# A change to a kernel

A Trainium2 kernel in raw Bass. Each change is traced through the code before it is run; then its result is given, and at the end why.

## The inputs

From the reference program:

~~~python
kernel_name = 'mk_hybrid_d2_jaxref_r8_2f08df'
~~~

The reference program's inputs, by name, type and shape:

~~~text
L0_attn_a_hidden_states: float32 [1, 1024, 256]
L0_attn_a_Wq: float32 [256, 256]
L0_attn_a_bq: float32 [256]
L0_attn_a_Wk: float32 [256, 256]
L0_attn_a_bk: float32 [256]
L0_attn_a_Wv: float32 [256, 256]
L0_attn_a_bv: float32 [256]
L0_attn_a_Wo: float32 [256, 256]
L0_attn_a_bo: float32 [256]
L0_attn_a_truth_gate: float32 [1]
L0_attn_a_balance_gate: float32 [1]
L0_attn_a_order_gate: float32 [1]
L0_attn_a_justice_gate: float32 [1]
L0_attn_a_harmony_gate: float32 [1]
L0_attn_b_Wq: float32 [256, 192]
L0_attn_b_Wk: float32 [256, 192]
L0_attn_b_Wv: float32 [256, 384]
L0_attn_b_Wa: float32 [256, 6]
L0_attn_b_Wb: float32 [256, 6]
L0_attn_b_Wg: float32 [256, 384]
L0_attn_b_Wo: float32 [384, 256]
L0_attn_b_conv_wq: float32 [192, 4]
L0_attn_b_conv_wk: float32 [192, 4]
L0_attn_b_conv_wv: float32 [384, 4]
L0_attn_b_A_log: float32 [6]
L0_attn_b_dt_bias: float32 [6]
L0_attn_b_norm_weight: float32 [64]
L0_ffn_W_up: float32 [1024, 256]
L0_ffn_W_gate: float32 [1024, 256]
L0_ffn_W_down: float32 [256, 1024]
L1_attn_a_key: float32 [2, 256, 256]
L1_attn_a_value: float32 [2, 256, 256]
L1_attn_a_Wqkv: float32 [768, 256]
L1_attn_a_Wproj: float32 [256, 256]
L1_attn_a_bproj: float32 [256]
L1_attn_b_Wqd: float32 [256, 64]
L1_attn_b_Wqu: float32 [64, 256]
L1_attn_b_Wqr: float32 [64, 1024]
L1_attn_b_Wkvd: float32 [256, 64]
L1_attn_b_Wku: float32 [64, 256]
L1_attn_b_Wvu: float32 [64, 256]
L1_attn_b_Wkr: float32 [256, 64]
L1_attn_b_Wo: float32 [256, 256]
L1_ffn_gate_w: float32 [8, 256]
L1_ffn_w_up: float32 [704, 256]
L1_ffn_w_gate: float32 [704, 256]
L1_ffn_w_down: float32 [256, 704]
L1_ffn_up_A: float32 [8, 16, 256]
L1_ffn_up_B: float32 [8, 704, 16]
L1_ffn_gate_A: float32 [8, 16, 256]
L1_ffn_gate_B: float32 [8, 704, 16]
L1_ffn_down_A: float32 [8, 16, 704]
L1_ffn_down_B: float32 [8, 256, 16]
~~~

## The kernel

This version passes the check below. Parts that the changes do not touch are left out, as marked.

~~~python
from contextlib import ExitStack
import numpy as np
import concourse.bass as bass
from concourse import mybir
F32 = mybir.dt.float32
BF16 = mybir.dt.bfloat16
U32 = mybir.dt.uint32
ALU = mybir.AluOpType
ACT = mybir.ActivationFunctionType
AX = mybir.AxisListType
P = 128
S = 1024
# ... lines 13 to 16 left out
NH2 = S // HALF
# ... lines 18 to 37 left out
        self.psum = self.ps("psum", [P, 8, HALF], F32)
# ... lines 39 to 55 left out
class Norm:
    PAIRS, BEHIND = NT // 2, 3
    def __init__(self, core, tag, scope, room=None):
        self.core, sem = core, lambda n: core.sem(f"{tag}_next_{n}")
# ... lines 60 to 65 left out
        core = self.core
# ... lines 67 to 76 left out
        core, two = self.core, slice(2 * p, 2 * p + 2)
# ... lines 78 to 85 left out
    def act(self, act):
        core = self.core
        def take(p):
            act.wait_ge(self.turned, p + 1)
            act.activation(core.XNT[:, :, 2 * p * P:(2 * p + 2) * P],
                           core.psum[:, p, :].rearrange("p (f n) -> p f n", f=KT), ACT.Copy).then_inc(self.taken, 1)
# ... lines 92 to 156 left out
class Ternary:
    HEADS_EACH, FROM = HEADS // 3, 1
    def __init__(self, core, sources, scope):
        self.core, self.sources = core, sources
# ... lines 161 to 165 left out
        core, n = self.core, KT * DE // SLICES
# ... lines 167 to 171 left out
        self.half = core.sb("half_scales", [P, 2], F32, scope)
# ... lines 173 to 193 left out
    def pool(self, pool):
# ... lines 195 to 199 left out
        for i, signs in enumerate((self.ups, self.gates, self.downs)):
# ... lines 201 to 220 left out
def ternary_ffn(nc, core, tag, weights, loads):
    scale, ups, gates, downs = weights.scale, weights.ups, weights.gates, weights.downs
    X, XNT, psum = core.X, core.XNT, core.psum
# ... lines 224 to 227 left out
    with ExitStack() as tmp:
# ... lines 229 to 237 left out
        with nc.Block() as block:
# ... lines 239 to 242 left out
            def _(pe):
                for u, (e, half) in enumerate(units):
# ... lines 245 to 249 left out
                    for j, w in enumerate((ups, gates)):
# ... lines 251 to 267 left out
            def _(act):
                for half in range(NH2):
                    for k in range(KT):
                        act.activation(XP[:, 0, k, cols(half)], XNT[:, k, cols(half)], ACT.Copy).then_inc(x_high, 1)
                    for k in range(KT):
                        act.wait_ge(x_rest, half * KT + k + 1)
                        act.activation(XP[:, 1, k, cols(half)], xr[:, k, cols(half)], ACT.Copy).then_inc(x_mid, 1)
                for u in range(len(units) + 2):
# ... lines 276 to 281 left out
                    if 1 <= u <= len(units):
                        e, half = units[u - 1]
                        act.wait_ge(hid, u)
                        act.activation(HP[:, 0, e, cols(half)], h32[:, (u - 1) % 2, :], ACT.Copy).then_inc(h_high, 1)
                    if u >= 2:
                        e, half = units[u - 2]
                        act.wait_ge(h_rest, u - 1)
                        act.activation(HP[:, 1, e, cols(half)], hr[:, u % 2, :], ACT.Copy).then_inc(h_mid, 1)
# ... lines 290 to 332 left out
def attention_heads(nc, core, tag, causal, V, O, q_max, k_max, keys, queries, shift_row, exp_kw,
                    shift_dt, mask=None, head_loads=None, prep=None, rope=None, aside=None):
    psum, ident = core.psum, core.ident
# ... lines 336 to 357 left out
    in_ring = {item: i for i, item in enumerate(ring)}
# ... lines 359 to 363 left out
    with ExitStack() as tmp:
# ... lines 365 to 380 left out
        with nc.Block() as block:
# ... lines 382 to 399 left out
            def _(pe):
# ... lines 401 to 404 left out
                def max_scores(m):
# ... lines 406 to 408 left out
                    for i, (a, b) in enumerate(pieces(qt)):
# ... lines 410 to 489 left out
            def _(dve):
                def row_max(m):
                    h, qt = m // NT, m % NT
                    for i, (a, b) in enumerate(pieces(qt)):
# ... lines 494 to 566 left out
            def _(act):
                def keep_out(h):
# ... lines 569 to 571 left out
                    act.activation(oT[:, h % 2, :], psum[:, PVB, 0:D], ACT.Copy).then_inc(o_kept, 1)
# ... lines 573 to 611 left out
def attention16(nc, core, tag, early, wv_d, wo_d, biases, gates, pos_d, next_loads, aside=None):
    X, XNT, psum, ident = core.X, core.XNT, core.psum, core.ident
    sem = lambda n: core.sem(f"{tag}_{n}")
    wq, wk, first_loaded, _ = early
    with ExitStack() as tmp:
# ... lines 617 to 619 left out
        with ExitStack() as tmp2:
# ... lines 621 to 636 left out
            hi, r1, mid, lo = (sem(n) for n in ("high", "rest", "middle", "low"))
# ... lines 638 to 642 left out
            def loads(sp):
                if gates is not None:
                    sp.dma_start(bqk[:].rearrange("p w k -> p (w k)"), biases["bqk"]).then_inc(gates_loaded, 16)
                    for i, name in enumerate(("justice", "order")):
# ... lines 647 to 653 left out
            class Prep:
# ... lines 655 to 689 left out
                def act(act):
                    def keep_full(n, half):
                        which, f = ORDER[n] // 2, ORDER[n] % 2
                        act.wait_ge(qk_ready, NH2 * n + half + 1)
                        if n >= 2:
                            act.wait_ge(r1, n - 1)
                            act.wait_ge(hi, n - 1)
# ... lines 697 to 701 left out
                    def high(n):
                        act.wait_ge(full_done, NH2 * (n + 1))
                        act.activation(parts[:, ORDER[n], 0, :], full[:, n % 2, :], ACT.Copy).then_inc(hi, 1)
                    def middle(n):
                        act.wait_ge(r1, n + 1)
                        act.activation(parts[:, ORDER[n], 1, :], rest[:, n % 2, :], ACT.Copy).then_inc(mid, 1)
                    def keep_v(t):
                        act.wait_ge(v_ready, 2 * (t // 2) + 2)
                        act.activation(V[:, t, :, 0:HD], psum[:, 4 + t // 2, (t % 2) * D:(t % 2 + 1) * D].rearrange(
                            "p (h d) -> p h d", d=HD), ACT.Copy,
# ... lines 712 to 733 left out
                def split(eng, n):
                    eng.wait_ge(hi, n + 1)
                    if n >= 2:
                        eng.wait_ge(lo, n - 1)
# ... lines 738 to 741 left out
                def split_low(eng, n):
                    eng.wait_ge(mid, n + 1)
                    eng.tensor_tensor(parts[:, ORDER[n], 2, :], rest[:, n % 2, :], parts[:, ORDER[n], 1, :],
                                      ALU.subtract).then_inc(lo, 1)
# ... lines 746 to 775 left out
            class Stacks:
                @staticmethod
                def stack(sp, h):
# ... lines 779 to 787 left out
                    sp.wait_ge(hi, n + 1)
                    copies(QS, f, 0, ROWS_012, 3)
                    sp.wait_ge(hi, n + 2)
# ... lines 791 to 795 left out
                    sp.wait_ge(lo, n + 1)
                    copies(QS, f, 2, ROWS_0, 1)
                    sp.wait_ge(lo, n + 2)
# ... lines 799 to 821 left out
def project_out(nc, core, tag, O, wo, next_loads, tiles=KT, OT=None, xn=None):
    X, psum, ident = core.X, core.psum, core.ident
    turned, kept, ready, added = (core.sem(f"{tag}_{n}") for n in ("o_turned", "o_features", "proj", "added"))
    with ExitStack() as tmp:
        OT = core.sb("attended_features", [P, tiles, S], F32, tmp) if OT is None else OT
        norm = Norm(core, tag, tmp, xn)
        with nc.Block() as block:
# ... lines 829 to 852 left out
            def _(act):
                for n in range(NH2 * tiles):
                    half, f = n // tiles, n % tiles
                    act.wait_ge(turned, n + 1)
                    act.activation(OT[:, f, half * HALF:(half + 1) * HALF], psum[:, n % 4, :],
                                   ACT.Copy).then_inc(kept, 1)
# ... lines 859 to 866 left out
GH, GK, GV = 6, 32, 64
# ... lines 868 to 877 left out
NBT = 3
CB = GH * (S // P) // NBT
# ... lines 880 to 895 left out
def gated_delta(nc, core, tag, d, early):
    def keep_busy(pe, bank_of, n):
        for _ in range(n):
            pe.matmul(psum[:, bank_of, :], ident[:], XNT[:, 0, 0:HALF], start=True, stop=True)
    X, XNT, psum, ident = core.X, core.XNT, core.psum, core.ident
    sem = lambda n: core.sem(f"{tag}_{n}")
    with ExitStack() as tmp:
# ... lines 903 to 915 left out
        with ExitStack() as mid_scope:
# ... lines 917 to 926 left out
            group = lambda q: slice(q * T32, (q + 1) * T32)
# ... lines 928 to 931 left out
            def compact_diagonals(act, pair):
                n, s = slot_of(2 * NT * pair)
                for q in range(4):
                    act.activation(AD[n][group(q), s:s + 2 * NT, :], EA[group(q), 2 * NT * pair:2 * NT * (pair + 1), group(q)],
                                   ACT.Copy).then_inc(compact[n], 1)
# ... lines 937 to 979 left out
            with ExitStack() as tmp2:
# ... lines 981 to 984 left out
                with ExitStack() as tmp3:
# ... lines 986 to 1001 left out
                    with nc.Block() as block:
# ... lines 1003 to 1056 left out
                        def _(act):
# ... lines 1058 to 1061 left out
                            for f in range(NF + 1):
# ... lines 1063 to 1065 left out
                                if f < NF:
                                    act.wait_ge(proj, f + 1)
                                    act.activation(Y[:, f, :], psum[:, 2 * (f % 2):2 * (f % 2) + 2, :
                                                                    ].rearrange("p a n -> p (a n)"),
                                                   ACT.Copy, scale=cw[:, f, TAPS - 1:TAPS]).then_inc(tapped, 1)
                                for t in GATES[f]:
                                    gate(t)
                                if f >= 1:
                                    for half in range(NH2):
# ... lines 1075 to 1080 left out
                                        act.activation(YT[:, 4 * half:4 * half + 4, (f - 1) * P:f * P],
                                                       psum[:, 4 + n % 2, :].rearrange("p (t n) -> p t n", t=4),
                                                       ACT.Copy).then_inc(kept, 1)
# ... lines 1084 to 1112 left out
                with ExitStack() as tmp3:
# ... lines 1114 to 1122 left out
                    with nc.Block() as block:
# ... lines 1124 to 1137 left out
                        def _(pe):
# ... lines 1139 to 1145 left out
                            keep_busy(pe, 7, 5)
                        @block.scalar
                        def _(act):
# ... lines 1149 to 1160 left out
                            act.activation(GT[:], psum[0:NT * GH, 2, 0:P], ACT.Copy).then_inc(gt_kept, 1)
# ... lines 1162 to 1208 left out
            with ExitStack() as tmp2:
# ... lines 1210 to 1224 left out
                with nc.Block() as block:
                    @block.gpsimd
                    def _(pool):
                        pool.memset(AD[1][:, GCH[1]:, :], 0.0)
                        for n, b in enumerate(blocks):
# ... lines 1230 to 1233 left out
                        for i, (o, src, f, w) in enumerate(((QE, QE, fk[:, 1], GK), (KBE[:], KD, fk[:, 3], GK))):
# ... lines 1235 to 1239 left out
                    def _(pe):
# ... lines 1241 to 1252 left out
                        def p_and_a(n):
# ... lines 1254 to 1259 left out
                            if n in (0, 2, 4):
                                keep_busy(pe, 2 + 2 * (n % 3), 1)
# ... lines 1262 to 1269 left out
                        for n in range(EACH):
                            if n == 2:
                                keep_busy(pe, 2, 1)
# ... lines 1273 to 1276 left out
                    def _(act):
                        def keep(n):
# ... lines 1279 to 1281 left out
                            act.activation(o[0:w, f, half * HALF:(half + 1) * HALF], psum[0:w, n % 2, :],
                                           ACT.Copy).then_inc(kept[0], 1)
# ... lines 1284 to 1294 left out
                            keep(4 + 2 * i)
                            decays(2 * i + 2)
                            if i == len(blocks) // 2 - 2:
                                keep(4 + 2 * i + 2)
                            decays(2 * i + 3)
                            if i in (2, 4):
                                act.wait_ge(a_done, 2 * i)
                                compact_diagonals(act, i // 2 - 1)
                    @block.vector
                    def _(dve):
                        four = lambda a: a.rearrange("p (a j) n -> p a j n", a=2)
                        def keep(n):
                            o, i, f, half = turns[n]
                            w = P if f == 0 else QKW - P
                            dve.wait_ge(turned, n + 1)
                            dve.tensor_copy(o[0:w, f, half * HALF:(half + 1) * HALF], psum[0:w, n % 2, :]
                                            ).then_inc(kept[1], 1)
                        def products(n):
                            c = of(blocks[n])
                            dve.wait_ge(e_exp, n + 1)
                            dve.wait_ge(pa_in, n + 1)
                            dve.tensor_tensor(four(PT[:, c]), slot(n)[:, :, :, 0], four(EA[:, c]), ALU.mult).then_inc(p_done, 1)
                            dve.wait_ge(p_done, n + 1)
                            dve.scalar_tensor_tensor(four(EA[:, c]), slot(n)[:, :, :, 1], -1.0, four(EA[:, c]),
                                                     ALU.mult, ALU.mult).then_inc(a_done, 1)
                        keep(1)
                        keep(3)
                        products(0)
                        keep(5)
                        products(1)
                        for i in range(len(blocks) // 2 - 1):
                            products(2 * i + 2)
                            keep(7 + 2 * i)
                            products(2 * i + 3)
            norm_scope.close()
            TT = core.sb("t_inverse_transposed", [P, GH * NT, P], F32, mid_scope)
            nWT = core.sb("minus_w_features", [P, 2, S], F32, mid_scope)
            with ExitStack() as tmp2:
                sb2 = lambda n, shape, dt=F32: core.sb(n, shape, dt, tmp2)
                T64 = sb2("t_first_half", [P, GH * NT, P // 2])
                X32 = sb2("a_times_t", [P, NBT, CB, T32])
                zeroed, kept_busy = sem("zeroed"), 4
                x16_in, x16_kept, y16_in, t32_done = (sem(n) for n in ("x16_in", "x16_kept", "y16_in", "t32_done"))
                columns_placed = sem("t_columns_placed")
                rows_placed, joined, y64_kept = ([sem(f"{n}_{b}") for b in range(NBT)] for n in
                                                 ("t_rows_placed", "other_blocks_joined", "y64_kept"))
                x_in, x_kept, y_in, w_in, w_kept = (sem(n) for n in ("x_in", "x_kept", "y_in", "w_in", "w_kept"))
                x64_in, x64_kept, y64_in = (sem(n) for n in ("x64_in", "x64_kept", "y64_in"))
                joined_first = sem("first_blocks_joined")
                W_OF = ((range(0, 4), P), (range(4, GH), QKW - P))
                chunks = lambda b: range(b * CB, (b + 1) * CB)
                blk = lambda b: slice(b * CB, (b + 1) * CB)
                bank = lambda b, i: psum[:, 2 * (b % BANKS) + i, 0:CB * T32].rearrange("p (c n) -> p c n", n=T32)
                last_half = lambda a, half: a[:, 2 * CB:].rearrange("p (h t) n -> p h t n", t=NT)[:, :, 4 * half:4 * half + 4]
                last_bank = lambda half: psum[:, 4 + half, :].rearrange("p (h t n) -> p h t n", t=4, n=P // 2)
                half_bank = lambda b: psum[:, 2 * (b % BANKS):2 * (b % BANKS) + 2, :].rearrange("p a (c n) -> p (a c) n", n=P // 2)[:, 0:CB]
                lo, hi = slice(0, P // 2), slice(P // 2, P)
                BANKS = 3
                def t_rows(q, c):
                    n, s = slot_of(c)
                    return AD[n][group(q), s, :]
                def t_columns(q, c):
                    n, s = slot_of(c)
                    return MA[n][group(q), s, :]
                X16 = lambda b: X32[:, b].rearrange("p c n -> p (c n)")
                sixteen = lambda a: a.rearrange("p (c n) -> p c n", n=T16)
                def keep_x16(act, b):
                    act.wait_ge(x16_in, b + 1)
                    act.activation(X16(b)[:, 0:CB * T16], psum[:, 2 * b, 0:CB * T16], ACT.Copy).then_inc(x16_kept, 1)
                def add_y16(dve, b):
                    n, s = slot_of(b * CB)
                    dve.wait_ge(y16_in, b + 1)
                    o = AD[n][:, s:s + CB, 0:T16]
                    dve.scalar_tensor_tensor(o, sixteen(psum[:, 2 * b + 1, 0:CB * T16]), high_half[:, 0:1], o,
                                             ALU.mult, ALU.add).then_inc(t32_done, 1)
                def place_rows(copy, b, **kw):
                    n, s = slot_of(b * CB)
                    for q in (0, 1):
                        copy(T64[group(q), blk(b), group(q)], AD[n][group(q), s:s + CB, :], **kw).then_inc(rows_placed[b], 1)
                def place_columns(copy, b, **kw):
# ... lines 1375 to 1382 stand in the diff
                with nc.Block() as block:
                    @block.tensor
                    def _(pe):
                        def w_features(f, half):
                            for b in (range(2), (2,))[f]:
                                pe.wait_ge(y64_kept[b], half + 1 if f else 1)
                                pe.wait_ge(joined[b], 2)
                                pe.wait_ge(columns_placed, 4 * b + 4)
                            if f:
                                pe.wait_ge(w_kept, half + 1)
                            for j in range(4):
                                t = 4 * half + j
                                for h in W_OF[f][0]:
                                    last = pe.matmul(psum[32 * (h % 4):32 * (h % 4) + 32, 6 + half, j * P:(j + 1) * P],
                                                     KBE[:, t, h, :], TT[:, h * NT + t, :], start=True, stop=True)
                            last.then_inc(w_in, 1)
                        def x16(b):
                            pe.wait_ge(t_turned[slot_of(b * CB)[0]], 1)
                            for i, c in enumerate(chunks(b)):
                                for q in range(4):
                                    last = pe.matmul(psum[group(q), 2 * b, i * T16:(i + 1) * T16], EA[group(q), c, group(q)],
                                                     t_rows(q, c)[:, 0:T16], start=True, stop=True)
                            last.then_inc(x16_in, 1)
                        def y16(b):
                            pe.wait_ge(t_turned[slot_of(b * CB)[0]], 2)
                            pe.wait_ge(x16_kept, b + 1)
                            for i, c in enumerate(chunks(b)):
                                for q in range(4):
                                    last = pe.matmul(psum[group(q), 2 * b + 1, i * T16:(i + 1) * T16], t_columns(q, c),
                                                     X16(b)[group(q), i * T16:(i + 1) * T16], start=True, stop=True)
                            last.then_inc(y16_in, 1)
                        def x32(b):
                            pe.wait_ge(t32_done, b + 1)
                            for i, c in enumerate(chunks(b)):
                                for q in (0, 2):
                                    last = pe.matmul(bank(b, 0)[group(q + 1), i], EA[group(q), c, group(q + 1)],
                                                     t_rows(q, c), start=True, stop=True)
                            last.then_inc(x_in, 1)
                        def y32(b):
# ... lines 1422 to 1430 stand in the diff
                            last.then_inc(y_in, 1)
                        def x64_waits(b):
                            pe.wait_ge(zeroed, 4)
                            pe.wait_ge(rows_placed[b], 2)
                            pe.wait_ge(joined_first, b + 1)
                            pe.wait_ge(joined[b], 2)
                        def x64(b, i):
                            c = b * CB + i
                            last = pe.matmul(half_bank(b)[hi, i], EA[lo, c, hi], T64[lo, c], start=True, stop=True)
                            if i == CB - 1:
                                last.then_inc(x64_in, 1)
                        def x64_last(half, i):
                            c = 2 * CB + NT * (i // 4) + 4 * half + i % 4
                            last = pe.matmul(last_bank(half)[hi, i // 4, i % 4], EA[lo, c, hi], T64[lo, c],
                                             start=True, stop=True)
                            if i == CB // 2 - 1:
                                last.then_inc(x64_in, 1)
                        def y64_waits(b):
                            pe.wait_ge(x64_kept, b + 1)
                            pe.wait_ge(columns_placed, 4 * min(b, 2) + 4)
                        def y64(b, i):
                            c = b * CB + i
                            last = pe.matmul(half_bank(b)[lo, i], T64[hi, c], TT[hi, c, hi], start=True, stop=True)
                            if i == CB - 1:
                                last.then_inc(y64_in, 1)
                        def y64_last(half, i):
                            c = 2 * CB + NT * (i // 4) + 4 * half + i % 4
                            last = pe.matmul(last_bank(half)[lo, i // 4, i % 4], T64[hi, c], TT[hi, c, hi],
                                             start=True, stop=True)
                            if i == CB // 2 - 1:
# ... lines 1461 to 1497 stand in the diff
                    @block.scalar
                    def _(act):
                        def keep_w(f, half):
                            w = W_OF[f][1]
                            act.wait_ge(w_in, NH2 * f + half + 1)
                            act.activation(nWT[0:w, f, half * HALF:(half + 1) * HALF], psum[0:w, 6 + half, :],
                                           ACT.Copy, scale=-1.0).then_inc(w_kept, 1)
                        def keep_x32(b):
                            act.wait_ge(x_in, b + 1)
                            for q in (1, 3):
                                act.activation(X32[group(q), b], bank(b, 0)[group(q)], ACT.Copy).then_inc(x_kept, 1)
                        def keep_x64(b):
                            act.wait_ge(x64_in, b + 1)
                            act.activation(T64[hi, blk(b)], half_bank(b)[hi], ACT.Copy).then_inc(x64_kept, 1)
                        copy = dict(func=ACT.Copy)
                        compact_diagonals(act, 2)
                        for o in (T64[group(0), :, group(1)], TT[group(1), :, group(0)], TT[group(3), :, group(2)],
                                  TT[hi, :, lo]):
                            rows, _, n = o.shape
                            act.activation(o, core.ones_sq[P - rows:, 0:n].unsqueeze(1).broadcast_to([rows, GH * NT, n]),
                                           ACT.Copy, scale=0.0).then_inc(zeroed, 1)
                        for b in range(2):
                            keep_x16(act, b)
                        for b in range(2):
# ... lines 1522 to 1548 stand in the diff
                        substitute(dve, 0, range(T16 - 1))
                        turn_t_blocks(dve, 0)
                        dve.wait_ge(compact[1], 4)
                        lay_a_blocks(dve, 1)
                        substitute(dve, 1, range(0, 6))
                        add_y16(dve, 0)
                        substitute(dve, 1, range(6, 11))
                        add_y16(dve, 1)
                        dve.wait_ge(t32_done, 2)
                        turn_rows(dve, 0)
# ... lines 1559 to 1575 stand in the diff
            O = core.sb("delta_out", [P, NT, VWD], F32, mid_scope)
            wo = core.sb("delta_wo", [P, 3, D], F32, mid_scope)
            with ExitStack() as tmp2:
                sb2 = lambda n, shape, dt=F32: core.sb(n, shape, dt, tmp2)
                St = sb2("state", [P, 2, GV])
                SD = EA.rearrange("p c n -> p (c n)")[:, 0:16 * GV].rearrange("p (a f h n) -> p a f h n", a=2, f=2, h=4)
                own = sb2("own_block", [P, 4, GV])
                U = sb2("u", [P, 2, VWD])
                spare = EA.rearrange("p c n -> p (c n)")[:, 16 * GV:]
                sq = spare[:, 0:2 * VWD].rearrange("p (a n) -> p a n", a=2)
                ms, rr = (spare[:, a:a + NT * GH].rearrange("p (t h) -> p t h", h=GH)
                          for a in (2 * VWD, 2 * VWD + NT * GH))
                squared, summed, ms_done, rooted, rr_done, scaled = (sem(n) for n in (
                    "o_squared", "o_square_sums", "o_mean_squares", "o_rms", "o_inverse_rms", "o_normed"))
                s0, u_in, u_kept, s_in, s_done, o_in, o_kept = (sem(n) for n in
                    ("state_zeroed", "u_in", "u_kept", "s_in", "s_done", "o_in", "o_kept"))
                blocked, own_in = sem("state_blocked"), sem("own_loaded")
                WID = ((P, 4), (QKW - P, 2))
                with nc.Block() as block:
                    @block.sync
                    def _(sp):
                        sp.dma_start(own[:].rearrange("p a n -> p (a n)"), d["own"]).then_inc(own_in, 16)
                        sp.dma_start(wo[:], d["wo"].rearrange("(k p) n -> p k n", p=P)).then_inc(wload, 16)
                        sp.wait_ge(wload, 16)
                    @block.tensor
                    def _(pe):
                        def by_state(o, lhsT, t):
                            for f, (w, nh) in enumerate(WID):
                                last = pe.matmul(o[:, f * 4 * GV:(f * 4 + nh) * GV], lhsT[0:w, f, t * P:(t + 1) * P],
                                                 SD[0:w, t % 2, f, 0:nh, :].rearrange("p a n -> p (a n)"),
                                                 start=False, stop=(f == 1), skip_group_check=True)
                            return last
                        def u_from_v(t):
                            if t >= 2:
                                pe.wait_ge(u_kept, t - 1)
                            for h in range(GH):
                                pe.matmul(psum[:, t % 2, h * GV:(h + 1) * GV], TT[:, h * NT + t, :], BV[:, t, h, :],
                                          start=(h == 0), stop=False, skip_group_check=True)
                        u_from_v(0)
                        keep_busy(pe, 7, 1)
                        for t in range(NT):
                            pe.wait_ge(blocked, 2 * t + 2)
                            by_state(psum[:, t % 2, 0:VWD], nWT, t).then_inc(u_in, 1)
                            if t + 1 < NT:
                                u_from_v(t + 1)
                            pe.wait_ge(u_kept, t + 1)
                            for h in range(GH):
                                rows = slice(32 * (h % 4), 32 * (h % 4) + 32)
                                last = pe.matmul(psum[rows, 4 + t % 2, (h // 4) * GV:(h // 4 + 1) * GV], KD[:, t, h, :],
                                                 U[:, t % 2, h * GV:(h + 1) * GV], start=True, stop=True)
                            last.then_inc(s_in, 1)
                            if t >= 2:
                                pe.wait_ge(o_kept, t - 1)
                            for h in range(GH):
                                pe.matmul(psum[:, 2 + t % 2, h * GV:(h + 1) * GV], PT[:, h * NT + t, :],
                                          U[:, t % 2, h * GV:(h + 1) * GV], start=(h == 0), stop=False,
                                          skip_group_check=True)
                            by_state(psum[:, 2 + t % 2, 0:VWD], QET, t).then_inc(o_in, 1)
                    @block.vector
                    def _(dve):
                        def mean_squares(t):
                            dve.wait_ge(squared, t + 1)
                            dve.reduce_sum(ms[:, t], sq[:, t % 2].rearrange("p (h c) -> p h c", c=GV), AX.X).then_inc(summed, 1)
                            dve.wait_ge(summed, t + 1)
                            dve.tensor_scalar(ms[:, t], ms[:, t], 1.0 / GV, RMS_EPS, ALU.mult, ALU.add).then_inc(ms_done, 1)
                        def norm_and_gate(t):
                            by_head = O[:, t].rearrange("p (h c) -> p h c", c=GV)
                            dve.wait_ge(rooted, t + 1)
                            dve.reciprocal(rr[:, t], ms[:, t]).then_inc(rr_done, 1)
                            dve.wait_ge(rr_done, t + 1)
                            dve.wait_ge(o_kept, t + 1)
                            dve.tensor_tensor(by_head, by_head, rr[:, t].unsqueeze(2).broadcast_to([P, GH, GV]),
                                              ALU.mult).then_inc(scaled, 1)
                            dve.wait_ge(scaled, t + 1)
                            dve.tensor_tensor(O[:, t], O[:, t], SG[:, t], ALU.mult)
                        dve.memset(St[:], 0.0).then_inc(s0, 1)
                        dve.memset(SD[:], 0.0).then_inc(blocked, 2)
                        dve.wait_ge(s0, 1)
                        dve.wait_ge(blocked, 2)
                        for t in range(NT):
# ... lines 1656 to 1665 left out
                            for f, (w, nh) in enumerate(WID):
# ... lines 1667 to 1674 left out
                            for f, (w, nh) in enumerate(WID):
# ... lines 1676 to 1682 left out
                    def _(act):
                        for t in range(NT):
# ... lines 1685 to 1688 left out
                            act.activation(O[:, t, :], psum[:, 2 + t % 2, 0:VWD], ACT.Copy).then_inc(o_kept, 1)
                            act.wait_ge(ms_done, t + 1)
                            act.activation(ms[:, t], ms[:, t], ACT.Sqrt).then_inc(rooted, 1)
            project_out(nc, core, tag, O, wo, None, tiles=3,
                        OT=PT[:].rearrange("p c n -> p (c n)")[:, 0:3 * S].rearrange("p (f n) -> p f n", f=3),
                        xn=TT[:].rearrange("p c n -> p (c n)")[:, 0:NT * D].rearrange("p (t n) -> p t n", t=NT))
NX = 8
RANK = 16
TOPK = 2
# ... lines 1698 to 1727 left out
def routed_ffn(nc, core, tag, w, router_loaded, loaded, all_loaded, next_loads, out_dram=None):
    X, XNT, psum, ident = core.X, core.XNT, core.psum, core.ident
    sem = lambda n: core.sem(f"{tag}_{n}")
    with ExitStack() as tmp:
        sb = lambda n, shape, dt=F32: core.sb(n, shape, dt, tmp)
        MASK = sb("expert_mask", [P, TOPK, S])
        CB = sb("weight_rows", [P, TOPK, S])
# ... lines 1735 to 1737 left out
        with ExitStack() as tmp2:
# ... lines 1739 to 1763 left out
            at = {s: i for i, s in enumerate(steps)}
            with nc.Block() as block:
                @block.tensor
                def _(pe):
                    def lora_in(half):
                        for j, wa in enumerate(("upA", "gtA")):
# ... lines 1770 to 1776 left out
                    def base(p):
                        for j, wb in enumerate(("up", "gt")):
# ... lines 1779 to 1809 left out
                    for p, k in steps:
# ... lines 1811 to 1825 left out
                        for j, wl in enumerate(("upB", "gtB")):
# ... lines 1827 to 1831 left out
                def _(pool):
                    pool.wait_ge(pmax, 1)
                    pool.partition_all_reduce(gm[:], pm[:], P, bass.bass_isa.ReduceOp.max).then_inc(gmax, 1)
                    for p, (half, f) in enumerate(pairs):
# ... lines 1836 to 1840 left out
                def _(act):
# ... lines 1842 to 1844 left out
                    for o in (MASK, CB):
                        for k in range(TOPK):
                            for half in range(NH2):
                                act.wait_ge(turned, n + 1)
                                act.activation(o[:, k, half * HALF:(half + 1) * HALF], psum[:, 4 + n % 2, :],
                                               ACT.Copy).then_inc(kept, 1)
                                n += 1
                    for i, (p, k) in enumerate(steps):
# ... lines 1853 to 1857 left out
                def _(dve):
# ... lines 1859 to 1892 left out
                    def lora_masked(half):
                        cols = slice(half * HALF, (half + 1) * HALF)
                        for j in range(2):
                            dve.wait_ge(z_in, 2 * half + j + 1)
                            for k, m in enumerate((MASK[:, 0, cols], MD[:, cols])):
# ... lines 1898 to 1904 left out
                    for i, (p, k) in enumerate(steps):
                        half, f = pairs[p]
                        dve.wait_ge(up_in, 2 * i + 2)
                        for rows, _, cols in tiles(p):
                            last = dve.tensor_tensor(gc[rows, i % 2, :], psum[rows, 2 * (p % BUF) + 1, :], CB[rows, k, cols],
# ... lines 1910 to 1917 left out
        with ExitStack() as tmp2:
# ... lines 1919 to 1921 left out
            with nc.Block() as block:
# ... lines 1923 to 1964 left out
                def _(dve):
                    for half in range(NH2):
                        cols = slice(half * HALF, (half + 1) * HALF)
                        for k, o in enumerate((DL, d1)):
# ... lines 1969 to 1994 left out
def latent_attention(nc, core, tag, d, early, next_loads):
    X, XNT, psum, ident = core.X, core.XNT, core.psum, core.ident
# ... lines 1997 to 1999 left out
    with ExitStack() as tmp:
# ... lines 2001 to 2003 left out
        with ExitStack() as tmpA:
# ... lines 2005 to 2037 left out
            class Prep:
# ... lines 2039 to 2082 left out
                def act(act):
                    for half in range(NH2):
                        act.wait_ge(l_in, half + 1)
                        act.activation(L[:, cols(half)], psum[:, half, :], ACT.Copy).then_inc(l_out, 1)
                    for half in range(NH2):
                        act.wait_ge(kr_cs, half + 1)
                        act.activation(moved[:, half, :], t[RD:, half, :], ACT.Copy).then_inc(kr_moved, 1)
# ... lines 2090 to 2092 left out
                    for b in range(2):
                        act.activation(Kb[0:RD, b, :], K[0:RD, 0, :], ACT.Copy).then_inc(kr_copied, 1)
                @staticmethod
                def keep_plain(act, u):
                    out, _, f = PLAIN[u]
                    for half in range(NH2):
                        act.wait_ge(f_in, 4 * (u // 2) + 2 * half + u % 2 + 1)
                        act.activation(out[:, f, cols(half)], psum[:, 2 * (u % 2) + half, :], ACT.Copy).then_inc(f_kept, 1)
                @staticmethod
                def act_last(act, move_rope):
                    act.activation(K[0:RD, 1, :], K[0:RD, 0, :], ACT.Copy).then_inc(kr_copied, 1)
# ... lines 2104 to 2106 left out
                    for b in range(4):
                        act.wait_ge(v_in, 2 * b + 2)
                        act.activation(V[:, 2 * b:2 * b + 2, :, 0:HD], psum[:, b, :].rearrange(
                            "p (a h d) -> p a h d", a=2, d=HD), ACT.Copy).then_inc(v_kept, 1)
# ... lines 2111 to 2155 left out
            class Rope:
                FIRST, BETWEEN, AT, AHEAD = (0, 1), {3: 2, 9: 3}, 5, 4
                @staticmethod
                def pe(pe, h, bank, ring_in):
                    if h == 0:
                        pe.wait_ge(rot, 4)
                    for half in range(NH2):
                        rows, source = (slice(0, LAT), L) if half == 0 else (slice(LAT, P), L2)
                        pe.matmul(bank(h, half), wq[rows, h, :], source[rows, cols(half)], start=True, stop=True
# ... lines 2165 to 2174 left out
                def act(act, h, half):
# ... lines 2176 to 2178 left out
                    act.activation(moved[:, i % 3, :], t[RD:, i % 3, :], ACT.Copy).then_inc(shifted, 1)
# ... lines 2180 to 2262 left out
        core = Core(nc, ctx)
# ... lines 2264 to 2349 left out
~~~

## The check

Each version is built for the chip and then run in the instruction-level simulator with its race detector on. The run must end, and the outputs must be finite and agree with the reference within bounds. A version can fail by a data race, a semaphore race, a deadlock, NaN or inf, wrong values, a read of memory that it has not written, or a refusal by the build. The simulator fills memory that was never written with NaN and refuses most reads of bytes that still belong to an earlier tile.

## Change 1, to the kernel above

~~~diff
--- before.py
+++ after.py
@@ -1375,8 +1375,8 @@
                     n, s = slot_of(b * CB)
                     for q in range(4):
                         copy(TT[group(q), blk(b), group(q)], MA[n][group(q), s:s + CB, :], **kw).then_inc(columns_placed, 1)
-                def join_first(copy, b, **kw):
-                    copy(T64[group(1), blk(b), group(0)], bank(b, 0)[group(1)], **kw).then_inc(joined_first, 1)
+                def join_first(dve, b):
+                    dve.transpose(T64[group(1), blk(b), group(0)], bank(b, 1)[group(0)]).then_inc(joined_first, 1)
                 def join(copy, b, **kw):
                     for q in (0, 2):
                         copy(TT[group(q), blk(b), group(q + 1)], bank(b, 1)[group(q)], **kw).then_inc(joined[b], 1)
@@ -1422,9 +1422,6 @@
                             pe.wait_ge(x_kept, 2 * (b + 1))
                             pe.wait_ge(t_turned[slot_of(b * CB)[0]], 3)
                             for i, c in enumerate(chunks(b)):
-                                pe.matmul(bank(b, 0)[group(1), i], t_columns(1, c), X32[group(1), b, i],
-                                          start=True, stop=True)
-                            for i, c in enumerate(chunks(b)):
                                 for q in (1, 3):
                                     last = pe.matmul(bank(b, 1)[group(q - 1), i], X32[group(q), b, i],
                                                      t_columns(q, c), start=True, stop=True)
@@ -1461,37 +1458,45 @@
                                 last.then_inc(y64_in, 1)
                         pe.wait_ge(swept[0], T16)
                         keep_busy(pe, 6, kept_busy)
-                        for stage in (x16, y16, x32, y32):
+                        for stage in (x16, y16):
                             for b in range(2):
                                 stage(b)
-                                keep_busy(pe, 6, 2 if stage in (x16, y16) else 1)
+                                keep_busy(pe, 6, 2)
+                        for b in range(2):
+                            x32(b)
+                            keep_busy(pe, 6, 1)
                         x16(2)
+                        keep_busy(pe, 6, 2)
+                        y32(0)
+                        keep_busy(pe, 6, 1)
+                        y16(2)
+                        keep_busy(pe, 6, 2)
+                        y32(1)
+                        keep_busy(pe, 6, 1)
                         x64_waits(0)
                         for i in range(CB):
                             x64(0, i)
-                        y16(2)
+                        x32(2)
                         x64_waits(1)
                         y64_waits(0)
                         for i in range(CB):
                             x64(1, i)
                             y64(0, i)
-                        x32(2)
+                        y32(2)
                         y64_waits(1)
                         for i in range(CB):
                             y64(1, i)
-                        y32(2)
+                        x64_waits(2)
+                        pe.wait_ge(joined[2], 2)
+                        for half in range(2):
+                            for i in range(CB // 2):
+                                x64_last(half, i)
                         w_features(0, 0)
                         w_features(0, 1)
-                        x64_waits(2)
-                        for i in range(CB // 2):
-                            x64_last(0, i)
-                        y64_waits(2)
-                        for i in range(CB // 2):
-                            x64_last(1, i)
-                            y64_last(0, i)
-                        y64_waits(3)
-                        for i in range(CB // 2):
-                            y64_last(1, i)
+                        for half in range(2):
+                            y64_waits(2 + half)
+                            for i in range(CB // 2):
+                                y64_last(half, i)
                         for half in range(NH2):
                             w_features(1, half)
                         keep_busy(pe, 0, kept_busy // 2)
@@ -1522,27 +1527,21 @@
                             act.wait_ge(t32_done, b + 1)
                             place_rows(act.activation, b, **copy)
                             keep_x32(b)
+                        keep_x16(act, 2)
                         for b in range(2):
                             act.wait_ge(y_in, b + 1)
-                            join_first(act.activation, b, **copy)
                             join(act.activation, b, **copy)
-                        keep_x16(act, 2)
-                        keep_x64(0)
-                        keep_x64(1)
-                        act.wait_ge(y64_in, 1)
-                        act.activation(TT[lo, blk(0), hi], half_bank(0)[lo], ACT.Copy).then_inc(y64_kept[0], 1)
                         act.wait_ge(t32_done, 3)
                         place_rows(act.activation, 2, **copy)
+                        keep_x64(0)
                         keep_x32(2)
-                        act.wait_ge(y_in, 3)
-                        join_first(act.activation, 2, **copy)
-                        keep_w(0, 0)
-                        keep_w(0, 1)
+                        keep_x64(1)
                         for half in range(2):
                             act.wait_ge(x64_in, 3 + half)
                             act.activation(last_half(T64, half)[hi], last_bank(half)[hi], ACT.Copy).then_inc(x64_kept, 1)
-                        for half in range(NH2):
-                            keep_w(1, half)
+                        for f in range(2):
+                            for half in range(NH2):
+                                keep_w(f, half)
                     @block.vector
                     def _(dve):
                         lay_a_blocks(dve, 0)
@@ -1559,17 +1558,24 @@
                         substitute(dve, 1, range(11, T16 - 1))
                         turn_t_blocks(dve, 1)
                         dve.wait_ge(t_turned[0], 3)
-                        for b in range(2):
-                            place_columns(dve.tensor_copy, b)
+                        place_columns(dve.tensor_copy, 0)
+                        dve.wait_ge(y_in, 1)
+                        join_first(dve, 0)
+                        place_columns(dve.tensor_copy, 1)
                         add_y16(dve, 2)
                         dve.wait_ge(t32_done, 3)
+                        dve.wait_ge(y_in, 2)
+                        join_first(dve, 1)
                         turn_rows(dve, 1)
                         dve.wait_ge(t_turned[1], 3)
                         place_columns(dve.tensor_copy, 2)
-                        dve.wait_ge(y64_in, 2)
-                        dve.tensor_copy(TT[lo, blk(1), hi], half_bank(1)[lo]).then_inc(y64_kept[1], 1)
-                        dve.wait_ge(y_in, 3)
-                        join(dve.tensor_copy, 2)
+                        for b in range(2):
+                            dve.wait_ge(y64_in, b + 1)
+                            dve.tensor_copy(TT[lo, blk(b), hi], half_bank(b)[lo]).then_inc(y64_kept[b], 1)
+                            if not b:
+                                dve.wait_ge(y_in, 3)
+                                join_first(dve, 2)
+                                join(dve.tensor_copy, 2)
                         for half in range(2):
                             dve.wait_ge(y64_in, 3 + half)
                             dve.tensor_copy(last_half(TT[:, :, hi], half)[lo], last_bank(half)[lo]).then_inc(y64_kept[2], 1)
~~~

### Trace

1. The hunks in order.
 - `join_first` becomes `dve.transpose(T64[group(1), blk(b), group(0)], bank(b, 1)[group(0)])`. It touches T64, PSUM bank 2b+1 and `joined_first`.
 - `y32` loses the matmuls into `bank(b, 0)[group(1)]`.
 - The PE order interleaves x16(2), y16(2), x32(2) and y32(2) with b = 0, 1. It groups x64_last before w_features(0) and y64_last after it.
 - The ACT order moves keep_x16(2) earlier and drops join_first and the y64 copy of block 0. keep_w all comes last.
 - DVE gains join_first for all b and both y64 copies, reordered around place_columns and turn_rows.

2. Value of the new block. The removed matmul gave t_columns(1,c)^T @ X32[group(1)]. The remaining q = 1 matmul has X32[group(1), b, i] stationary and t_columns(1, c) moving, and it writes `bank(b, 1)[group(0), i]`. That is the transpose of the old product. CB = 6*8/3 = 16, so the source is [32,16,32]: sixteen 32x32 blocks. The DVE transposes 32x32 blocks, which is what is needed. Block i lands in T64 chunk 16b+i, columns 0..31. The values agree.

3. Operand legality. The source is one PSUM tensor, fp32, 16*32*4 = 2048 bytes, one bank. The output is fp32 SBUF starting at partition 32. One input means no second PSUM input and no two-SBUF-input hang. The Trainium skill does not forbid PSUM as the source of the 32x32 transpose. The bodies of turn_t_blocks and turn_rows are left out, so the form they use cannot be compared.

4. Does anything still need bank(b,0)[group(1)] from y32? `keep_x32` reads it after `x_in`, before y32, and the only reader of y32's product there was the old join_first. Nothing reads the removed result.

5. PE, first part. x16(0), x16(1) write banks 0, 2; y16 writes 1, 3; x32 writes 0, 2 after t32_done 1, 2. x16(2) writes bank 4 after t_turned for its slot, supplied by `turn_t_blocks(dve, 1)` before any new DVE wait. ACT keep_x16(2) sits before the joins, so y16(2)'s `x16_kept >= 3` does not depend on y_in. y32(0) needs x_kept 2, from keep_x32(0). y16(2) writes bank 5. y32(1) needs x_kept 4, already due on ACT.

6. Can DVE block this? It waits y_in 1 after place_columns(0). PE reaches y32(0) with t_turned[0] = 3 already made. DVE then does join_first(0), place_columns(1), and add_y16(2) on y16_in 3, which follows y32(0). t32_done becomes 3. y_in 2 follows y16(2) on PE, and join_first(1) follows. No cycle.

7. Middle. x64_waits(0) needs joined_first 1, joined[0] 2 and rows_placed[0] 2, all available. x32(2) needs t32_done 3. ACT after join(1) waits t32_done 3, places rows 2, and keep_x64(0) gives x64_kept 1. PE needs that plus columns_placed 4 for y64(0). ACT keep_x32(2) gives x_kept 6, and y32(2) also needs turn_rows(1), which precedes DVE's y64_in wait. So y_in 3 arrives. DVE has y64_in 1, copies block 0, then join_first(2) and join(2). Meanwhile y64_waits(1) has x64_kept 2 and columns_placed 8. y64_in 2 releases the second copy.

8. End. x64_waits(2) gets joined_first 3, rows_placed[2] 2, joined[2] 2. x64_last gives x64_in 3, 4; ACT gives x64_kept 3, 4 before keep_w. w_features(0,*) waits y64_kept[0], y64_kept[1] and columns_placed 8, all from DVE. y64_last waits x64_kept 3, 4 and columns_placed 12, from place_columns(2). w_features(1,half) waits y64_kept[2] and w_kept half+1, which ACT reaches. The run ends.

9. Semaphore mix. joined_first is now incremented only by DVE, in order b = 0, 1, 2. joined[0], joined[1] are ACT's and joined[2] is DVE's; y64_kept is all DVE. Each count has one producing engine, so no foreign increment can satisfy a wait.

10. PSUM reuse against PE writes. x64(b) writes banks 2b and 2b+1, partitions 64..127, after both readers of bank 2b+1 finish (`joined_first`, `joined[b]`); bank 2b's reader finished by x_kept. x32(2) overwrites bank 4 after x16_kept 3 and t32_done 3. y32(2) overwrites bank 5 after add_y16(2), by t32_done 3. x64_last uses banks 4, 5 after joined[2] and joined_first 3. y64_last(1) writes bank 5 while DVE may read bank 4. w_features uses banks 6, 7. The final keep_busy on bank 0 follows y64_kept[0].

11. SBUF reuse. X32[:,2] is written by keep_x16(2), read by y16(2), then rewritten by keep_x32(2) after x_in 3, behind y16 on PE. T64[lo] is complete for x64: rows placed, T64[group(0),:,group(1)] zeroed, T64[group(1),:,group(0)] joined_first. y64's TT[hi,c,hi] has its columns placed and join's q = 2 block. No stale or unwritten read is found.

12. Do ACT and DVE meet in one bank? For b = 0 both wait only y_in 1. ACT `join` reads bank 1 group(0), then group(2); DVE join_first reads bank 1 group(0). The same holds for b = 1 in bank 3. Nothing orders the pair. By the Trainium skill's PSUM page, two engines reading one bank and quadrant at once collide on silicon, reads against reads included. As a memory race there is no writer: the bytes come from y32 and both reads end before x64. Whether the check counts such a read pair is not shown by the printed lines. For b = 2 both reads are on DVE.

13. Weighing. The counts close, the transpose algebra is right, and PE writes are guarded against every reader. The one exposure is the unordered read pair of step 12, a real hardware hazard. It fails here only if the detector treats two reads as a bank conflict. The riskiest new access is join_first's PSUM read; against overwriting it is closed by `pe.wait_ge(joined_first, b + 1)`. The forecast is a narrow pass, with a bank conflict in bank 1 as the alternative.

Verdict before the run: it passes the check (chance of passing: 60 in 100).

### Result

The version failed with a data race.

~~~text
PsumBankConflict: PSUM bank conflict (core 0): Activation READ(psum) and the earlier DVE READ(psum) both use PSUM bank 1, partitions 0-31, and nothing orders them: the earlier instruction is DVE instruction #670 and engine Activation is only synchronized with DVE instructions through #664.
Prior Instruction I-7947 : DVE StreamTranspose wait:S[gd_y_in_254]>=1 out=[dt.float32@t_first_half_235_set+98304:[[3072, 32], [64, 16], [1, 32]]] in=[dt.float32@psum_set+512:[[4096, 32], [1, 512]]]  update:S[gd_first_blocks_joined_260]++1
Current Instruction I-7775 : ACT Activation wait:S[gd_y_in_254]>=1 out=[dt.float32@t_inverse_transposed_233_set+32:[[6144, 32], [128, 16], [1, 32]]] in=[dt.float32@psum_set+512:[[4096, 32], [1, 512]], 0, 1, 0] func=ActivationFunctionType.Copy  update:S[gd_other_blocks_joined_0_246]++1
~~~

## Trying a fix

Step 12 found it: bank 1, partitions 0-31 is `bank(0, 1)[group(0)]`, DVE #670 is `join_first`, I-7775 is ACT's `join`, synchronized only through #664. ACT must wait on `joined_first`; inside the loop that also covers bank 3.

~~~diff
--- before.py
+++ after.py
@@ -1531,4 +1531,5 @@
                         for b in range(2):
                             act.wait_ge(y_in, b + 1)
+                            act.wait_ge(joined_first, b + 1)
                             join(act.activation, b, **copy)
                         act.wait_ge(t32_done, 3)
~~~

Each ACT `join` now follows the DVE transpose of the same bank. The new risk is a cycle. For b = 1, `joined_first` 2 needs `y_in` 2 and `t32_done` 3; these need `x_kept` 4 and `x16_kept` 3, both given by ACT before the loop, and PE reaches `y32(1)` without any join. For b = 2 both reads are on DVE. A fault hidden behind the first remains possible, but a pass is likely. Chance of passing: 87 in 100.

The patched version passed the check.

The pass confirms that `joined_first` orders each ACT `join` behind the transpose of the same bank; no separate run tested bank 3, and the patched version was not run on a chip. The patch cures the fault. It gives up the overlap of `join` with the transpose, and it holds back the q = 2 copy too, which reads partitions 64-95 and did not collide. `act.wait_ge(y_in, b + 1)` is now implied by the new wait.

## Why change 1 failed

The deciding rule is stated by the message and by the Trainium skill's PSUM page: two engines may not be in one bank and 32-partition quadrant together, reads against reads included. Before the change, `join_first` and `join` for blocks 0 and 1 both ran on ACT, in program order. A run on the chip could go wrong too: the skill page reports a collision error and mostly wrong data for reads that overlap in time.

The trace in hindsight. Step 12 wrote "Nothing orders the pair" and then treated the check's view as open: "Whether the check counts such a read pair is not shown". Step 12's finding of the unordered pair holds; the error was in step 13, which forecast a pass over it. The page cited in step 12 includes read pairs, and the result counts the PSUM bank conflict as a data race. "As a memory race there is no writer" was therefore beside the point.

Step 9 asked only whether each count had one producer, which does not show that consumers on two engines are kept apart. Step 4 could have shown the contrast. The old `join_first` read `bank(b, 0)[group(1)]` on ACT for every b. For block 2 that was bank 4, while DVE's `join` read bank 5.

Step 10 sets PE writes against both readers of bank 2b+1, and does not ask whether those readers are ordered against each other.

Step 1 also has a slip that does not bear on the fault: DVE did not gain both y64 copies. It already made the copy of block 1 and gained only that of block 0.

To carry over. When a PSUM access is added, or moves to another engine, bank or quadrant, list every other engine's access to that bank and 32-partition quadrant, reads included. Two readers on different engines that are released by the same semaphore value, with nothing else between them, are unordered; in one bank and quadrant they count as a conflict.
